# A change to a kernel

A Trainium2 kernel in raw Bass. Each change is traced through the code before it is run; then its result is given, and at the end why.

## The inputs

From the reference program:

~~~python
kernel_name = 'mk_gnn_resnorm_d4_gnn_r32_2d9e6f'
~~~

The reference program's inputs, by name, type and shape:

~~~text
x: float32 [50000, 48]
src: int32 [50000]
dst: int32 [50000]
edge_attr_40: float32 [50000, 40]
edge_weight: float32 [50000]
edge_weight1: float32 [50000, 1]
node_type_119: int32 [50000]
node_vec: float32 [50000]
L1_gnn_W1: float32 [48, 40]
L1_gnn_b1: float32 [48]
L1_gnn_W2: float32 [48, 48]
L1_gnn_b2: float32 [48]
L1_gnn_emb: float32 [119, 32]
L1_gnn_adaptW: float32 [32, 32]
L1_gnn_gamma: float32 [48]
L1_gnn_beta: float32 [48]
L2_gnn_W: float32 [48, 48]
L2_gnn_b: float32 [48]
L3_gnn_W: float32 [48, 48]
L3_gnn_b: float32 [48]
L3_gnn_gamma: float32 [48]
L3_gnn_beta: float32 [48]
~~~

## The kernel

This version passes the check below. Parts that the changes do not touch are left out, as marked.

~~~python
import concourse.bass as bass
from concourse import mybir
from contextlib import ExitStack
F32 = mybir.dt.float32
I32 = mybir.dt.int32
BF16 = mybir.dt.bfloat16
FP16 = mybir.dt.float16
ALU = mybir.AluOpType
ACT = mybir.ActivationFunctionType
AX = mybir.AxisListType
P = 128
N = 50000
H = 48
GE = 32
R = 40
NEL = 119
T = 392
FULL = N // P
REST = N - FULL * P
U = 8
IT = T // U
# ... lines 22 to 24 left out
TA = T + W
C0 = H + 1
C1 = H + 2
E0 = H + 1
K0 = H + 1 + GE
K1 = H + GE + 1
L = T
# ... lines 32 to 37 stand in the diff
EPS = 1e-5
AW = 6144
PI = 3.141592653589793
class Tally:
    def __init__(self, sem):
        self.sem, self.base, self.per, self.it, self.k = sem, 0, 0, 0, 0
# ... lines 44 to 56 left out
class Own:
    def __init__(self, eng, sem):
        self.eng, self.sem, self.k = eng, sem, 0
# ... lines 60 to 65 left out
    def renew(self):
        if self.k:
            self.eng.wait_ge(self.sem, self.k)
            self.eng.sem_clear(self.sem)
            self.k = 0
def is_reg(v):
    return not isinstance(v, int)
def wait(eng, sem, v):
    if is_reg(v) or v > 0:
        eng.wait_ge(sem, v)
def turns(eng, n, body):
    body(0)
    with eng.Fori(1, n - 1) as i:
# ... lines 79 to 84 left out
def segments(eng, body):
    for n, (a, b, w) in enumerate(SEGS):
        body(a, w, w)
        with eng.Fori(a + 1, b - 1) as i:
            body(i, w, w)
        body(b - 1, w, SEGS[n + 1][2] if n + 1 < len(SEGS) else None)
def build(nc, x, src, dst, attr, ew, ew1, ntype, nvec, W1, b1, W2, b2, emb, adaptW, gamma, beta,
          L2W, L2b, L3W, L3b, L3g, L3be, out):
    ctx = ExitStack()
    with ctx:
        def sb(name, shape, dt=F32):
            return ctx.enter_context(nc.sbuf_tensor(name, shape, dt))
        def sem(name):
            return ctx.enter_context(nc.semaphore(name))
# ... lines 99 to 102 left out
        tab2 = dram("tab2", (P * T, PARTS * H), BF16)
        tab3 = dram("tab3", (P * T, PARTS * H), BF16)
        aggs = [dram(f"agg{k}", (P * T + P, C1)) for k in range(TABLES)]
        srcrow = dram("srcrow", (T * P,))
        srcemb = dram("srcemb", (P, T * GE))
# ... lines 108 to 113 left out
        X = sb("X", [P, T, H])
        ACC = sb("ACC", [P, TA * C0])
        acc0 = ACC[:, :].rearrange("p (j c) -> p j c", c=C0)
        acc = acc0[:, :, 0:H]
        cols = sb("cols", [P, 5, T])
        dcol, scol, lcol, ecol, mcol = (cols[:, a, :] for a in range(5))
        relc = sb("relc", [P, T])
        wcol = sb("wcol", [P, T])
        gsrc = sb("gsrc", [P, T], I32)
        gdst = sb("gdst", [P, T], I32)
        base = sb("base", [1, T], I32)
        smax = sb("smax", [P, TA])
        ident = sb("ident", [P, P])
# ... lines 127 to 132 left out
        pcol = sb("pcol", [P, 8])
        trash, halfpi, epsc, valid = (pcol[:, a:a + 1] for a in (0, 2, 3, 4))
        idx = sb("idx", [P, 2, Q], I32)
        flag = sb("flag", [1, 1], I32)
# ... lines 137 to 144 left out
        EU = wsm[0:NEL, 192:256]
        b1c = wsm[0:H, 256:257]
        embT = wsm[0:GE, 257:257 + NEL]
        adT = wsm[0:GE, 376:408]
# ... lines 149 to 151 left out
        adraw = wsm[0:GE, 544:576]
        b1raw = wsm[0:1, 576:624]
        vecs = [wsm[:, 624 + 48 * a:672 + 48 * a] for a in range(5)]
        A1 = sb("A1", [P, AW])
# ... lines 156 to 163 stand in the diff
        sdi = sdi.bitcast(I32)
# ... lines 165 to 170 stand in the diff
        def cut(n):
            nonlocal o
            o += n
            assert o <= AW, o
            return A1[:, o - n:o]
        gat = cut(U * K1).rearrange("p (k c) -> p k c", k=U)
        gatb = gat.rearrange("p k c -> p (k c)")[:, 0:U * PARTS * H // 2].bitcast(BF16).rearrange(
            "p (k b c) -> p k b c", k=U, b=PARTS)
# ... lines 179 to 184 left out
        tmpi, tmpr = A1[:, S0 + 1024:S0 + 1024 + T].bitcast(I32), A1[:, S0 + 1536:S0 + 1536 + T]
# ... lines 186 to 188 left out
        resc = mcol
        att = [ACC[:, 160 * s:160 * s + 160].rearrange("p (k c) -> p k c", k=Q) for s in range(2)]
        vse = [ACC[:, 320 + 128 * s:448 + 128 * s].rearrange("p (k c) -> p k c", k=Q) for s in range(2)]
        attT = [ACC[0:R, 600 + 512 * s:1112 + 512 * s] for s in range(2)]
        hid = [ACC[0:H + 1, 1700 + 512 * s:2212 + 512 * s] for s in range(2)]
        msg = [ACC[:, 2800 + 200 * s:3000 + 200 * s].rearrange("p (k c) -> p k c", k=Q) for s in range(2)]
        osum = [ACC[:, 3200 + 200 * s:3400 + 200 * s].rearrange("p (k c) -> p k c", k=Q) for s in range(2)]
        eqm = [ACC[:, 3600 + 512 * s:4112 + 512 * s].rearrange("p (k c) -> p k c", k=Q) for s in range(2)]
        uv = ACC[:, 4700:4828].rearrange("p (k c) -> p k c", k=Q)
        m1 = ACC[:, 4900:5092].rearrange("p (k c) -> p k c", k=Q)
        m2 = ACC[:, 5100:5292].rearrange("p (k c) -> p k c", k=Q)
        adp = ACC[:, 5300:5304]
        qmu = ACC[:, 5304:5308]
        rank = ACC[:, 5308:5316].rearrange("p (g k) -> p g k", g=2)
        idf = ACC[:, 5316:5320]
        aload = [[ACC[:, 5400 + 700 * (4 * s + k):6100 + 700 * (4 * s + k)] for k in range(TABLES)] for s in range(2)]
        NCOL = CH * H
        ybuf, sbuf_, tbuf, ubuf = (A1[:, NCOL * a:NCOL * (a + 1)] for a in range(4))
        stg = [A1[:, 2800 + 1008 * s:3808 + 1008 * s].bitcast(BF16).rearrange("p (j b c) -> p j b c", b=PARTS, c=H)
# ... lines 208 to 220 left out
        psum = ctx.enter_context(nc.psum_tensor("psum", [P, 8, 512], F32))
# ... lines 222 to 232 left out
        r_go, r_zero, r_init, r_ld, r_use, r_pl, r_x, r_ix, r_st, r_q, r_bk, r_lm, r_ex, r_w, r_mm, r_df, r_dx, \
            r_new, r_sc, r_dv, r_mf, r_mx = (sem("r_" + n) for n in (
                "go", "zero", "init", "ld", "use", "pl", "x", "ix", "st", "q", "bk", "lm", "ex", "w", "mm", "df",
                "dx", "new", "sc", "dv", "mf", "mx"))
# ... lines 237 to 243 stand in the diff
        s_rowd = sem("s_rowd")
        s_tp = sem("s_tp")
# ... lines 246 to 252 stand in the diff
        s_dv = sem("s_dv")
        s_pl = sem("s_pl")
        s_tick = sem("s_tick")
        s_ask, s_ans = sem("s_ask"), sem("s_ans")
# ... lines 257 to 286 left out
        def in2(j):
            return is_reg(j) or 0 <= j < IT
        def pipeline(eng, body):
            for i in range(-2, 3):
                body(i)
            with eng.Fori(0, (IT - 5) // 2) as q:
# ... lines 293 to 298 left out
        def _(sp):
            def residual(r):
                sp.wait_ge(s_flag, 3)
                more = sp.value_load(flag[0:1, 0:1], min_val=0, max_val=T * P)
                with sp.If(more > 0):
                    sp.wait_ge(r_zero, r + 1)
                    with sp.Fori(0, NC) as c:
# ... lines 306 to 309 left out
                    with sp.Fori(1, NC) as c:
                        sp.wait_ge(r_use, c * 1 + NC * r)
                        sp.dma_start(rchunk, statev[:, bass.ds(c * (CH * CR), CH * CR)]).then_inc(r_ld, 16)
            sp.wait_ge(s_pad, 1)
            sp.dma_start(sdi[0:P - 1, :], dst[0:(P - 1) * L].rearrange("(p e) -> p e", e=L)).then_inc(s_scan, 16)
            sp.dma_start(sdi[P - 1:P, 0:LAST], dst[(P - 1) * L:N].rearrange("(a e) -> a e", a=1)).then_inc(s_scan, 16)
            lg = ew1.rearrange("e a -> (e a)")
            sp.dma_start(slog[0:P - 1, :], lg[0:(P - 1) * L].rearrange("(p e) -> p e", e=L)).then_inc(s_scan, 16)
            sp.dma_start(slog[P - 1:P, 0:LAST], lg[(P - 1) * L:N].rearrange("(a e) -> a e", a=1)).then_inc(s_scan, 16)
            sp.dma_start(RI[0:6, 0, 3, :], dst[384 * P:FULL * P].rearrange("(p e) -> p e", e=P)).then_inc(s_rows, 16)
            for a, arr in enumerate((dst, src, ew1.rearrange("e a -> (e a)"), ew, nvec)):
                to = RI[:, a] if a < 2 else RF[:, a]
                sp.dma_start(to[:, 0:3, :], arr[0:384 * P].rearrange("(b p e) -> p b e", b=3, e=P)).then_inc(s_rows, 16)
# ... lines 323 to 328 stand in the diff
                           (L2BD[2 * H:, 0:H], L2b.rearrange("(a n) -> a n", a=1)),
                           (L2BD[2 * H:, H:], L2b.rearrange("(a n) -> a n", a=1)),
                           (b1raw, b1.rearrange("(a n) -> a n", a=1))):
# ... lines 332 to 365 stand in the diff
                    for k in range(Q):
                        sp.wait_ge(s_ga[g * Q + k], it * 16 + 16)
                    sp.dma_start(srcemb[:, bass.ds(it * (U * GE) + g * Q * GE, Q * GE)].rearrange("p (k c) -> p k c", k=Q),
                                 gat[:, g * Q:(g + 1) * Q, E0:K0]).then_inc(s_vs[g], 16)
# ... lines 370 to 373 left out
            with sp.Fori(0, IT) as it:
                side0(it)
            residual(0)
            def out0(c):
                sp.wait_ge(s_n0, c * 1 + 1)
                sp.dma_start(tab1v[:, bass.ds(c * CH, CH), 0:H], X[:, bass.ds(c * CH, CH), :]).then_inc(s_t1, 16)
            turns(sp, NC, out0)
            def load1(it, last=False):
                for g in range(2):
                    n = it * 2 + g
                    tail = last and g == 1
                    wait(sp, s_at, n - 1)
                    wait(sp, s_rs, n - 1)
                    if tail:
                        r = FULL - (T - Q)
                        sp.dma_start(att[g][:, 0:r, :], attr[(T - Q) * P:FULL * P, :].rearrange("(k p) c -> p k c", p=P)).then_inc(s_al[g], 16)
                        sp.dma_start(att[g][0:REST, r, :], attr[FULL * P:N, :]).then_inc(s_al[g], 16)
                    else:
                        sp.dma_start(att[g], attr[bass.ds(n * (Q * P), Q * P), :].rearrange("(k p) c -> p k c", p=P)).then_inc(s_al[g], 16)
                    sp.dma_start(vse[g], srcemb[:, bass.ds(n * (Q * GE), Q * GE)].rearrange("p (k c) -> p k c", k=Q)).then_inc(s_al[g], 16)
                    sp.dma_start(drow[g], srcrow[bass.ds(n * (Q * P), Q * P)].partition_broadcast(P)).then_inc(s_al[g], 16)
# ... lines 395 to 399 left out
            with sp.Fori(1, IT - 1) as it:
# ... lines 401 to 404 left out
            def load_a(c, s):
                wait(sp, s_agg, c - 1)
# ... lines 407 to 413 left out
            with sp.Fori(0, NC // 2 - 1) as q:
# ... lines 415 to 426 left out
            def out3(c):
                sp.wait_ge(s_n3, c * 1 + 1)
                sp.dma_start(out[bass.ds(c * (CH * P), CH * P), :].rearrange("(j p) c -> p j c", p=P),
                             X[:, bass.ds(c * CH, CH), :]).then_inc(s_out, 16)
# ... lines 431 to 434 left out
            sp.dma_start(out[j * P:FULL * P, :].rearrange("(j p) c -> p j c", p=P), X[:, j:FULL, :]).then_inc(s_out, 16)
            sp.dma_start(out[FULL * P:N, :], X[0:REST, FULL, :]).then_inc(s_out, 16)
# ... lines 437 to 439 left out
        def _(pool):
            own = Tally(s_pl)
            def link(ins):
                pool.wait_ge(s_pl, own.add(ins))
            def tick(v):
                if is_reg(v):
                    pool.sem_inc(s_tick)
            link(pool.memset(ident[:, :], 0.0))
            link(pool.affine_select(out=ident[:, :], in_=ident[:, :], compare_op=ALU.not_equal, fill=1.0,
# ... lines 449 to 453 left out
            link(pool.iota(pcol[:, 6:7], [[1, 1]], base=0, channel_multiplier=1, allow_small_or_imprecise_dtypes=True))
            link(pool.iota(trash, [[1, 1]], base=P * T, channel_multiplier=1, allow_small_or_imprecise_dtypes=True))
            pool.memset(ones[:, :], 1.0).then_inc(s_const, 1)
            rows_read = [own.value()]
            def indices(index, it, g, round_):
                if round_ or is_reg(it) or it > 0:
                    for k in range(Q):
                        pool.wait_ge(s_ga[g * Q + k], it * 16 + 16 * IT * round_)
                tick(it)
                pool.tensor_copy(idx[:, g, :], index[:, bass.ds(it * U + g * Q, Q)]).then_inc(s_pl, 1)
            def gathers(table, to, it, g, free, ahead):
                free()
                pool.wait_ge(s_pl, it * 2 + g + 1 + rows_read[0])
                tick(it)
# ... lines 468 to 472 left out
            def all_gathers(table, to, round_, free):
                def body(it):
                    for g in range(2):
                        n = (it, 1) if g == 0 else (it + 1, 0)
                        more = is_reg(it) or n[0] < IT
# ... lines 478 to 482 left out
            def residual(r, table):
                pool.wait_ge(s_flag, 3)
                more = pool.value_load(flag[0:1, 0:1], min_val=0, max_val=T * P)
                with pool.If(more > 0):
# ... lines 487 to 490 left out
                    def body(i):
                        n = i + T * r
                        wait(pool, r_sc, n * 16)
                        pool.tensor_copy(idx[:, 0, 0:1], gsrc[:, bass.ds(i, 1)]).then_inc(r_pl, 1)
                        pool.wait_ge(r_pl, n + 1)
                        tick(i)
# ... lines 497 to 500 left out
                        tick(i)
                        pool.indirect_dma_start(rst, None, states[:, :],
                                                bass.IndirectOffsetOnAxis(ap=idx[:, 1, 0:1], axis=0)).then_inc(r_st, 16)
                        pool.wait_ge(r_new, n + 1)
                        tick(i)
# ... lines 506 to 511 stand in the diff
            def free0(it, g):
                n = it * 2 + g
                if is_reg(it) or it > 0:
                    pool.wait_ge(s_vs[g], it * 16)
                    pool.wait_ge(s_mm[0], n * 1 - 1)
                    tick(it)
# ... lines 518 to 521 left out
            def free1(it, g):
                n = it * 2 + g
                if is_reg(it) or it > 0:
                    pool.wait_ge(s_ms, n * 1 - 1)
                    tick(it)
            def scatter(it, g):
# ... lines 528 to 530 left out
                for k in range(Q):
                    wait(pool, s_sc[(1 - g) * Q + k], it * 16 + 16 * g)
                tick(it)
                for k in range(Q):
                    if k == Q // 2:
                        pool.wait_ge(s_oc, n * 2 + 2)
                        tick(it)
# ... lines 538 to 552 left out
            with pool.Fori(1, IT - 1) as it:
# ... lines 554 to 556 left out
            for layer in range(1, 3):
# ... lines 558 to 562 left out
                def free2(it, g):
                    n = it * 2 + g
                    if is_reg(it) or it > 0:
                        pool.wait_ge(s_mm[layer], n * 1 - 1)
                        tick(it)
# ... lines 568 to 570 left out
        def _(act):
            def tick(v):
                if is_reg(v):
                    act.sem_inc(s_tick)
# ... lines 575 to 581 left out
            def emb_out(m, s):
                act.wait_ge(s_zm, m * 1 + 1)
                if is_reg(m) or m > 1:
                    act.wait_ge(s_zs[s], 16 * (m - s))
                ps = psum[:, s, :].rearrange("p (t c) -> p t c", c=2 * GE)
                act.copy(st0[s][:, :, E0:K0], ps[:, :, 0:GE])
                act.copy(stu[s][:, :, 0:GE], ps[:, :, GE:2 * GE]).then_inc(s_ze, 1)
# ... lines 589 to 693 left out
            def nodes2(i):
                js = bass.ds((i - 2) * U, U)
                if in2(i - 2):
                    act.wait_ge(s_pa, i + NC - 1)
                    wait(act, s_t3, (i - 2) * 16)
                    tick(i)
                    act.copy(stg[0][:, 0:U, 0, :], acc[:, js, :]).then_inc(s_pb, 1)
                if in2(i + 1):
                    act.wait_ge(s_ntp, i + 2)
                    wait(act, s_nmm, i + 1)
# ... lines 704 to 707 left out
                if in2(i - 1):
                    act.wait_ge(s_ntp2, i)
                    wait(act, s_nmm2, i - 1)
                    act.copy(hT2, psum[0:2 * H, 2, :]).then_inc(s_ncp2, 1)
                if in2(i):
# ... lines 713 to 715 left out
                    act.copy(X[:, bass.ds(i * U, U), :], v3(x2buf, U)).then_inc(s_nx, 1)
            pipeline(act, nodes2)
            def squares3(q):
                for s in range(2):
                    c = q * 2 + s
                    act.wait_ge(s_bs, c + 1 + NC)
                    if is_reg(q) or q > 0:
                        act.wait_ge(s_bm, c - 1 + NC)
                    tick(c)
                    act.activation(v3(sqrs[s]), acc[:, bass.ds(c * CH, CH), :], ACT.Square).then_inc(s_bq, 1)
            turns(act, NC // 2, squares3)
            answer(ybuf[:, 0:H], tbuf[:, 0:H], ACT.Sqrt, bias=epsc, scale=1.0 / N)
# ... lines 728 to 731 left out
        def _(pe):
            tile = [slice(k * P, (k + 1) * P) for k in range(U)]
            def tick(v):
                if is_reg(v):
                    pe.sem_inc(s_tick)
            def residual(r):
                pe.wait_ge(s_flag, 3)
                more = pe.value_load(flag[0:1, 0:1], min_val=0, max_val=T * P)
                with pe.If(more > 0):
                    def body(i):
                        n = i + T * r
                        pe.wait_ge(r_q, n + 1)
                        tick(i)
                        mm = pe.matmul(psum[:, 0, 0:P], ones[:, :], rdk, start=True, stop=True)
                        if r == 0:
                            mm = pe.matmul(psum[:, 0, P:2 * P], ones[:, :], rdl, start=True, stop=True)
                        mm.then_inc(r_bk, 1)
                        pe.wait_ge(r_w, n + 1)
                        tick(i)
# ... lines 751 to 754 left out
            for k, of in enumerate((sdst[:, 0:1], sdst[:, L - 1:L], smx[:, 0:1], smx[:, L - 1:L])):
                t = pe.transpose(psum[0:1, 7, k * P:(k + 1) * P], of, ident[:, :])
            t.then_inc(s_sb, 1)
            pe.wait_ge(s_sg, 2)
            for k in range(2):
                t = pe.transpose(psum[:, 6, k:k + 1], seg[2][:, k::2], ident[0:1, 0:1])
            t.then_inc(s_sb, 1)
            pe.wait_ge(s_w, 16 * 16)
            pe.transpose(psum[0:R, 0, 0:H], w1raw, ident[0:H, 0:H])
            pe.transpose(psum[0:H, 0, 64:64 + H], w2raw, ident[0:H, 0:H])
            pe.transpose(psum[0:H, 0, 128:128 + H], l2raw, ident[0:H, 0:H])
            pe.transpose(psum[0:GE, 0, 192:192 + GE], adraw, ident[0:GE, 0:GE])
            pe.transpose(psum[0:GE, 0, 256:256 + NEL], EU[:, 0:GE], ident[0:NEL, 0:NEL])
            pe.transpose(psum[0:H, 0, 400:401], b1raw, ident[0:1, 0:1]).then_inc(s_tp, 1)
            pe.wait_ge(s_cp, 1)
            pe.matmul(psum[0:NEL, 0, 0:GE], embT, adT, start=True, stop=True).then_inc(s_tp, 1)
            pe.wait_ge(s_rowf, 1)
            for a in range(5):
                for b in range(4):
                    n = P if b < 3 else U
                    t = pe.transpose(psum[:, 1 + a, b * P:b * P + n], RF[0:n, a, b, :], ident[0:n, 0:n])
                t.then_inc(s_tp, 1)
            pe.wait_ge(s_cp, 7)
            pe.wait_ge(s_flag, 1)
            pe.matmul(psum[:, 6, 0:T], ones[0:1, :], tmpc[0:1, :], start=True, stop=True).then_inc(s_bb, 1)
            pe.wait_ge(s_flag, 2)
# ... lines 781 to 797 stand in the diff
                n = P if b < 3 else U
                t = pe.transpose(psum[:, 4, b * P:b * P + n], wrw[0:n, b, :], ident[0:n, 0:n])
            t.then_inc(s_wt, 1)
            def group0(it, g, W):
                n = it * 2 + g
                wait(pe, s_cm[0], n - 1)
                for k in range(Q):
                    pe.wait_ge(s_oh[0], it * U + g * Q + k + 1)
                    pe.wait_ge(s_ga[g * Q + k], it * 16 + 16)
                    for w in range(W):
                        at = ((k % 2) * W + w) * C0
                        mm = pe.matmul(psum[:, 2 * g + k // 2, at:at + C0], oneh0[:, g * Q + k, tile[w]],
                                       gat[:, g * Q + k, 0:C0], start=True, stop=True)
                mm.then_inc(s_mm[0], 1)
# ... lines 812 to 816 left out
            def hidden1(it, g):
                n = it * 2 + g
                pe.wait_ge(s_al[g], it * 48 + 48 if is_reg(it) or it < IT - 1 or g == 0 else it * 48 + 64)
                wait(pe, s_ac, n - 1)
                wait(pe, s_oc, n * 2 - 2)
                tick(it)
                for k in range(Q):
                    t = pe.transpose(psum[0:R, g, tile[k]], att[g][:, k, :], ident[:, :])
                t.then_inc(s_at, 1)
                pe.wait_ge(s_ac, n * 1 + 1)
                wait(pe, s_si, n - 1)
                tick(it)
                pe.matmul(psum[0:H, 2 + g, :], W1T, attT[g], start=True, stop=True).then_inc(s_hd, 1)
            def gates1(it, g):
                n = it * 2 + g
                pe.wait_ge(s_si, n * 1 + 1)
                wait(pe, s_ms, n - 1)
                for k in range(Q):
                    mm = pe.matmul(psum[:, 4 + g, k * H:(k + 1) * H], hid[g][:, tile[k]], W2T, start=True, stop=True)
                mm.then_inc(s_gt, 1)
            def equal1(it, g):
# ... lines 838 to 840 left out
                for k in range(Q):
                    h, at = k // 2, k % 2 * C1
                    mm = pe.matmul(psum[:, 6 * (1 - h) + g, at:at + C1], eqm[g][:, k, :], msg[g][:, k, :], start=True, stop=True)
                    if k % 2:
                        mm.then_inc(s_os, 1)
            def body1(it):
# ... lines 847 to 849 left out
                if is_reg(it) or it < IT - 1:
                    hidden1(it + 1, 0)
                equal1(it, 1)
                if is_reg(it) or it < IT - 1:
# ... lines 854 to 858 left out
            def sum1(q):
                for s in range(2):
# ... lines 861 to 864 left out
                    for h in range(2):
                        half = slice(h * CH // 2 * C1, (h + 1) * CH // 2 * C1)
                        for k in range(TABLES):
                            mm = pe.matmul(psum[:, 2 * s + h, 0:CH // 2 * C1], ident[:, :], aload[s][k][:, half],
                                           start=k == 0, stop=k == TABLES - 1)
                    mm.then_inc(s_agg, 1)
            turns(pe, NC // 2, sum1)
            for layer in range(1, 3):
                def group2(it, g, W):
                    n = it * 2 + g
                    wait(pe, s_cm[layer], n - 1)
                    for k in range(Q):
                        pe.wait_ge(s_oh[layer], it * U + g * Q + k + 1)
                        pe.wait_ge(s_ga[g * Q + k], it * 16 + 16 + 16 * IT * (1 + layer))
                        for w in range(W):
# ... lines 880 to 883 left out
                            for b in range(PARTS):
                                mm = pe.matmul(psum[:, 2 * g + k // 2, at:at + H], oneh[:, g * Q + k, tile[w]],
                                               gatb[:, g * Q + k, b, :], start=b == 0, stop=b == PARTS - 1)
                    mm.then_inc(s_mm[layer], 1)
# ... lines 888 to 894 left out
                def flip(buf, bank, done):
                    for k in range(U // 2):
                        t = pe.transpose(psum[0:2 * H, bank, tile[k]], buf[:, 2 * k * H:2 * (k + 1) * H], ident[:, :])
                    t.then_inc(done, 1)
                def times(to, wgt, bank, done):
                    for k in range(U // 2):
                        mm = pe.matmul(psum[:, bank, 2 * k * H:2 * (k + 1) * H], to[:, tile[k]], wgt, start=True, stop=True)
                    mm.then_inc(done, 1)
                def nodes2(i):
                    if in2(i + 1):
                        pe.wait_ge(s_na, i + 2)
                        wait(pe, s_ncp, i + 1)
                        tick(i)
                        flip(r2buf, 0, s_ntp)
                    if in2(i - 1):
                        pe.wait_ge(s_na2, i)
                        wait(pe, s_ncp2, i - 1)
                        tick(i)
                        flip(x2buf, 2, s_ntp2)
                    if in2(i + 1):
                        pe.wait_ge(s_ncp, i + 2)
                        wait(pe, s_nrd, i + 1)
                        times(hT, L2BD, 4, s_nmm)
                    if in2(i - 1):
                        pe.wait_ge(s_ncp2, i)
                        wait(pe, s_nrd2, i - 1)
# ... lines 921 to 923 left out
            def colsum(bank, c, rows, first=False, last=False):
                for h in range(2):
                    mm = pe.matmul(psum[:, bank, 0:NCOL // 2], ones[:, :], rows(h), start=first and h == 0,
                                   stop=last and h == 1)
                return mm
            def sums3(c):
                pe.wait_ge(s_bs, c + 1)
                tick(c)
                colsum(0, c, lambda h: acc[:, bass.ds(c * CH + h * (CH // 2), CH // 2), :],
                       not is_reg(c) and c == 0, not is_reg(c) and c == NC - 1).then_inc(s_bm, 1)
            turns(pe, NC, sums3)
            def squares3(q):
                for s in range(2):
                    c = q * 2 + s
                    pe.wait_ge(s_bq, c + 1)
                    colsum(1, c, lambda h: sqrs[s][:, h * NCOL // 2:(h + 1) * NCOL // 2],
                           not is_reg(c) and c == 0, not is_reg(c) and c == NC - 1).then_inc(s_bm, 1)
            turns(pe, NC // 2, squares3)
        @block.vector
        def _(dve):
            own = Own(dve, s_dv)
            V = nc.vector
            def link(ins):
                dve.wait_ge(s_dv, own.add(ins))
            def note(ins):
                own.add(ins)
            def tick(v):
                if is_reg(v):
                    dve.sem_inc(s_tick)
            def sync():
                dve.wait_ge(s_dv, own.value())
            note(V.memset(RI[:, :, 3, :], -1))
            note(V.memset(RF[:, 2:5, 3, :], 0.0))
            note(V.memset(W2T, 0.0))
# ... lines 958 to 968 stand in the diff
            note(V.memset(halfpi, PI / 2.0))
            note(V.memset(epsc, EPS))
            link(V.memset(valid, 0.0))
            V.memset(pcol[0:64, 4:5], 1.0).then_inc(s_pad, 1)
            note(V.memset(pcol[64:64 + REST - 64, 4:5], 1.0))
# ... lines 974 to 978 left out
            def longest(to, pen, fwd, val):
                n = val.shape[-1]
                link(V.tensor_tensor_scan(fwd, pen, val, -BIG, ALU.add, ALU.max))
                note(V.tensor_copy(to[:, 0:1], fwd[:, n - 1:n]))
# ... lines 983 to 986 left out
            note(V.tensor_tensor(sbwd[:, 0:L - 1], sdst[:, 1:L], sdst[:, 0:L - 1], ALU.is_lt))
            same(spen, sdst)
            link(V.scalar_tensor_tensor(sbwd[:, 0:L - 1], sdst[:, 1:L], 1.0, sbwd[:, 0:L - 1], ALU.add, ALU.mult))
            link(V.tensor_reduce(viol, sbwd[:, 0:L - 1], AX.X, ALU.max))
            longest(sbwd, spen, sfwd, slog)
            link(V.tensor_copy(smx, sbwd[:, ::-1]))
            dve.sem_inc(s_sg)
            dve.wait_ge(s_sb, 1)
            for k in range(2):
                note(V.tensor_copy(seg[k].rearrange("a (p t) -> a t p", t=2),
# ... lines 997 to 1000 left out
            link(V.tensor_reduce(violr, seg[2][:, 0:255], AX.X, ALU.max))
# ... lines 1002 to 1005 left out
            dve.sem_inc(s_sg)
# ... lines 1007 to 1011 left out
            V.tensor_tensor(sfwd, slog, smx, ALU.subtract).then_inc(s_ask, 1)
# ... lines 1013 to 1016 left out
            note(V.tensor_copy(W1T, psum[0:R, 0, 0:H]))
            note(V.tensor_copy(W2T[0:H, :], psum[0:H, 0, 64:64 + H]))
            note(V.tensor_copy(L2BD[0:H, 0:H], psum[0:H, 0, 128:128 + H]))
            note(V.tensor_copy(adT, psum[0:GE, 0, 192:192 + GE]))
            note(V.tensor_copy(b1c, psum[0:H, 0, 400:401]))
            V.tensor_copy(embT, psum[0:GE, 0, 256:256 + NEL]).then_inc(s_cp, 1)
# ... lines 1023 to 1028 stand in the diff
            dve.wait_ge(s_cp, 7)
            link(V.tensor_scalar(tmpc[0:1, :], dcol[0:1, :], 0.0, float(N - 1), ALU.max, ALU.min))
            link(V.tensor_copy(tmpi[0:1, :], tmpc[0:1, :]))
            link(V.tensor_scalar(base[:, :], tmpi[0:1, :], 7, None, ALU.arith_shift_right))
            V.tensor_scalar(tmpc[0:1, :], base[:, :], float(P), None, ALU.mult).then_inc(s_flag, 1)
            dve.wait_ge(s_bb, 1)
            link(V.tensor_tensor(relc[:, :], dcol, psum[:, 6, 0:T], ALU.subtract))
            link(V.tensor_scalar(tmpc[:, :], relc[:, :], 0.0, None, ALU.is_ge))
            for a, b, w in SEGS:
                js = slice(a * U, b * U)
                note(V.scalar_tensor_tensor(tmpd[:, js], relc[:, js], float(w * P), tmpc[:, js], ALU.is_lt, ALU.mult))
# ... lines 1040 to 1042 left out
            link(V.tensor_reduce(flagr[:, :], tmpc[:, :], AX.X, ALU.max))
# ... lines 1044 to 1046 left out
            link(V.tensor_reduce(flagf[:, 0:1], psum[0:1, 7, 0:P], AX.X, ALU.max))
# ... lines 1048 to 1052 left out
            link(V.tensor_scalar(relc[:, :], relc[:, :], noks[:, 1:2], None, ALU.subtract))
# ... lines 1054 to 1057 left out
                link(V.tensor_scalar(to[:, :], tmpi[:, :], 7, None, ALU.arith_shift_right))
                link(V.tensor_scalar(tmpi[:, :], tmpi[:, :], P - 1, None, ALU.bitwise_and))
                link(V.scalar_tensor_tensor(to[:, :], tmpi[:, :], float(T), to[:, :], ALU.mult, ALU.add))
            V.tensor_copy(tmpc[:, 0:1], dcol[:, 0:1]).then_inc(s_prep, 1)
# ... lines 1062 to 1080 stand in the diff
                emb_oh(q * 2, 0)
                emb_oh(q * 2 + 1, 1)
            emb_oh(IT - 1, 0)
            dve.wait_ge(s_wt, 1)
            link(V.tensor_copy(wcol[:, :], psum[:, 4, 0:T]))
# ... lines 1086 to 1091 stand in the diff
            dve.wait_ge(s_zs[1], 32 * (IT // 2))
            note(V.memset(ACC[:, :], 0.0))
            sync()
            dve.sem_inc(s_acz)
            def residual(r):
                more = V.value_load(flag[0:1, 0:1], min_val=0, max_val=T * P)
                with dve.If(more > 0):
# ... lines 1099 to 1102 left out
                    def link(ins):
                        dve.wait_ge(r_dv, mine.add(ins))
# ... lines 1105 to 1107 left out
                    dve.sem_inc(r_zero)
                    dve.sem_inc(r_go)
                    def body(i):
# ... lines 1111 to 1114 left out
                        wait(dve, r_sc, n * 16)
                        tick(i)
                        link(V.tensor_scalar(rc[0], key, 0.0, None, ALU.is_ge))
                        link(V.tensor_scalar(rc[1], gdst[:, one], trash, None, ALU.subtract))
                        link(V.tensor_tensor(rc[2], rc[0], rc[1], ALU.mult))
                        link(V.tensor_scalar(idx[:, 1, 0:1], rc[2], trash, None, ALU.add))
                        dve.sem_inc(r_ix)
                        link(V.tensor_scalar(rdk, ident[:, :], key, None, ALU.mult))
                        if r == 0:
                            link(V.tensor_scalar(rdl, ident[:, :], lcol[:, one], None, ALU.mult))
                        dve.sem_inc(r_q)
                        dve.wait_ge(r_bk, n + 1)
                        link(V.tensor_scalar(req, psum[:, 0, 0:P], key, None, ALU.is_equal))
                        link(V.tensor_tensor_reduce(out=rjunk, in0=req, in1=tril[:, :], scale=1.0, scalar=0.0,
                                                    op0=ALU.mult, op1=ALU.add, accum_out=rc[3]))
                        link(V.tensor_scalar(rc[4], rc[3], 0.0, None, ALU.is_equal))
# ... lines 1131 to 1133 left out
                        if r == 0:
                            link(V.tensor_scalar(rt1, psum[:, 0, 0:P], key, -BIG, ALU.not_equal, ALU.mult))
                            tick(i)
                            link(V.tensor_tensor_reduce(out=rjunk, in0=rt1, in1=psum[:, 0, P:2 * P], scale=1.0,
                                                        scalar=-BIG * 8, op0=ALU.add, op1=ALU.max, accum_out=rc[5]))
                            link(V.tensor_tensor(rc[6], lcol[:, one], rc[5], ALU.subtract))
                            dve.sem_inc(r_lm)
                            dve.wait_ge(r_ex, n + 1)
                            link(V.tensor_scalar(rw[:, 0:H], gat[:, 0, 0:H], rw[:, H:H + 1], None, ALU.mult))
                        else:
                            if is_reg(i):
                                tick(i)
                            link(V.tensor_tensor(rw[:, 0:H], gatb[:, 0, 0, :], gatb[:, 0, 1, :], ALU.add))
                            link(V.tensor_tensor(rw[:, 0:H], rw[:, 0:H], gatb[:, 0, 2, :], ALU.add))
                        dve.sem_inc(r_w)
                        dve.wait_ge(r_st, n * 16 + 16)
                        if r == 0:
# ... lines 1151 to 1153 left out
                            dve.sem_inc(r_df)
# ... lines 1155 to 1165 left out
                        dve.sem_inc(r_new)
# ... lines 1167 to 1170 left out
                    def merge(c):
# ... lines 1172 to 1176 left out
                        else:
# ... lines 1178 to 1181 left out
                            dve.sem_inc(r_mf)
# ... lines 1183 to 1190 left out
                        dve.sem_inc(r_use)
# ... lines 1192 to 1200 left out
            def edges(layer):
                def produce(it, g, W):
# ... lines 1203 to 1205 left out
                    for k in range(Q):
                        i = it * U + g * Q + k
                        if layer == 0:
                            V.tensor_scalar(oneh0[:, g * Q + k, 0:W * P], iota[:, 0:W * P], relc[:, bass.ds(i, 1)],
                                            wcol[:, bass.ds(i, 1)], ALU.is_equal, ALU.mult).then_inc(s_oh[0], 1)
                        else:
                            V.tensor_scalar(oneh[:, g * Q + k, 0:W * P], iota[:, 0:W * P], relc[:, bass.ds(i, 1)], None,
                                            ALU.is_equal).then_inc(s_oh[layer], 1)
                def combine(it, g, W, js):
# ... lines 1215 to 1222 left out
                    dve.sem_inc(s_cm[layer])
# ... lines 1224 to 1248 left out
            def norm(y, sq, sm, to, c, n=CH, free=None):
# ... lines 1250 to 1255 left out
                V.tensor_tensor(v3(y, n), v3(y, n), bc(sm[0], n), ALU.subtract).then_inc(s_cen, 1)
                yield
                dve.wait_ge(s_sq, c + 1)
                V.tensor_reduce(sm[1][:, 0:n], v3(sq, n), AX.X, ALU.add).then_inc(s_var, 1)
# ... lines 1260 to 1291 left out
            def norm0(c, s, norm_done):
                yield from norm(rows_[s], sqrs[s], sums0[s], X[:, bass.ds(c * CH, CH), :], c)
                dve.sem_inc(s_n0)
# ... lines 1295 to 1319 left out
            dve.sem_inc(s_acz)
            def group1(it, g):
                n = it * 2 + g
                sl = [slice(k * P, (k + 1) * P) for k in range(Q)]
                dve.wait_ge(s_al[g], it * 48 + 48 if is_reg(it) or it < IT - 1 or g == 0 else it * 48 + 64)
                wait(dve, s_os, n * 2 - 2)
# ... lines 1326 to 1329 left out
                dve.sem_inc(s_eq)
# ... lines 1331 to 1341 left out
                if is_reg(it):
                    dve.sem_inc(s_tick)
# ... lines 1344 to 1346 left out
                dve.sem_inc(s_rs)
# ... lines 1348 to 1353 left out
                dve.sem_inc(s_ms)
# ... lines 1355 to 1360 left out
            def chain1(q, s):
# ... lines 1362 to 1379 left out
                dve.sem_inc(s_sum)
# ... lines 1381 to 1396 left out
                V.tensor_tensor(v3(y), X[:, js, :], bc(sm[5]), ALU.mult).then_inc(s_pa, 1)
                yield
                dve.wait_ge(s_pb, c + 1)
                V.tensor_tensor(v3(y), v3(y), stg[s][:, :, 0, :], ALU.subtract).then_inc(s_pc, 1)
                yield
                dve.wait_ge(s_pd, c + 1)
                V.tensor_tensor(stg[s][:, :, 2, :], v3(y), stg[s][:, :, 1, :], ALU.subtract).then_inc(s_n1, 1)
# ... lines 1404 to 1420 left out
            def rows2(j):
# ... lines 1422 to 1428 left out
                wait(dve, s_ntp, j)
# ... lines 1430 to 1434 left out
                dve.sem_inc(s_na)
            def table3(j):
# ... lines 1437 to 1442 left out
                dve.sem_inc(s_nrd2)
                dve.sem_inc(s_pa)
                dve.wait_ge(s_pb, j + NC + 1)
                tick(j)
                V.tensor_tensor(v3(pbuf, U), acc[:, js, :], stg[0][:, 0:U, 0, :], ALU.subtract).then_inc(s_pc, 1)
                yield
                dve.wait_ge(s_pd, j + NC + 1)
                V.tensor_tensor(stg[0][:, 0:U, 2, :], v3(pbuf, U), stg[0][:, 0:U, 1, :], ALU.subtract).then_inc(s_n2, 1)
            def norm2(j):
                js = bass.ds(j * U, U)
                dve.wait_ge(s_nmm, j + 1)
                wait(dve, s_nx, j)
# ... lines 1455 to 1459 left out
                dve.sem_inc(s_nrd)
                yield from norm(n2buf, sbuf_, sums[0], v3(x2buf, U), j + 3 * NC, U,
                                free=lambda: wait(dve, s_ntp2, j))
                dve.sem_inc(s_na2)
# ... lines 1464 to 1471 left out
            def zero3(c, v):
# ... lines 1473 to 1476 left out
                dve.sem_inc(s_bs)
# ... lines 1478 to 1505 left out
            def chain3(c, s):
# ... lines 1507 to 1519 left out
                dve.sem_inc(s_n3)
# ... lines 1521 to 1543 left out
~~~

## The check

Each version is built for the chip and then run in the instruction-level simulator with its race detector on. The run must end, and the outputs must be finite and agree with the reference within bounds. A version can fail by a data race, a semaphore race, a deadlock, NaN or inf, wrong values, a read of memory that it has not written, or a refusal by the build. The simulator fills memory that was never written with NaN and refuses most reads of bytes that still belong to an earlier tile. The race detector takes semaphore waits and drains, with what follows from them, as order. Queue order serves between TensorE's matmuls and transposes, except in the row-tile case below; on another engine it does not order a compute instruction's write after an earlier compute instruction's read, whatever the distance. It also counts as data races, when nothing orders them, two engines on one PSUM bank and 32-partition quadrant, reads included; two matmuls from different row tiles of one tiling mode into one bank and quadrant; and two Pool instructions in which different Q7 cores both read or both write the same 16 partitions, the cores being counted from each operand's start partition. A wait on an engine's compute instruction covers its earlier compute instructions. Most reads of SBUF or PSUM bytes last written under another tensor's name are refused, padding included.

## Change 1, to the kernel above

~~~diff
--- before.py
+++ after.py
@@ -32,6 +32,9 @@
 LAST = N - (P - 1) * L
 TABLES = 4
 CH = 14
+ZC = 512
+ZR = T * P // ZC
+XC = 64
 NC = T // CH
 BIG = 2.0 ** 120
 PARTS = 3
@@ -156,8 +159,7 @@
         idxs = sb("idxs", [P, 2, Q], I32)
         RI = ACC[:, 0:1024].bitcast(I32).rearrange("p (a b e) -> p a b e", a=2, b=4)
         RF = ACC[:, 1024:3584].rearrange("p (a b e) -> p a b e", a=5, b=4)
-        zb = [ACC[0:NEL, 4096 + 1024 * s:5120 + 1024 * s].bitcast(I32) for s in range(2)]
-        zoh = [ACC[0:NEL, 6144 + 1024 * s:7168 + 1024 * s] for s in range(2)]
+        zoh = [ACC[0:NEL, 6144 + 512 * s:6656 + 512 * s].bitcast(BF16) for s in range(2)]
         st0 = [ACC[:, 8192 + 648 * s:8840 + 648 * s].rearrange("p (t c) -> p t c", t=U) for s in range(2)]
         stu = [ACC[:, 9600 + 264 * s:9864 + 264 * s].rearrange("p (t c) -> p t c", t=U) for s in range(2)]
         sdi, sdst, slog, spen, sfwd, sbwd, smx = (ACC[:, 10240 + 400 * a:10240 + 400 * a + L] for a in range(7))
@@ -165,6 +167,11 @@
         wrw = ACC[:, 13312:13824].rearrange("p (b e) -> p b e", b=4)
         seg = [ACC[0:1, 13824 + 256 * a:14080 + 256 * a] for a in range(5)]
         nmx = ACC[:, 15360:15362]
+        zri = ACC[0:ZR, 15400:15912].bitcast(I32)
+        zrb = ACC[0:ZR, 15920:16176].bitcast(BF16)
+        identb = ACC[:, 16180:16244].bitcast(BF16)
+        EUb = ACC[0:NEL, 16250:16346].bitcast(BF16).rearrange("p (b c) -> p b c", b=PARTS)
+        EUr = ACC[0:NEL, 16350:16414]
         viol = ACC[:, 15364:15365]
         violr = ACC[0:1, 15368:15369]
         o = 0
@@ -237,7 +244,8 @@
         s_const = sem("s_const")
         s_pad = sem("s_pad")
         s_rows = sem("s_rows")
-        s_x = sem("s_x")
+        s_x = [sem(f"s_x{k}") for k in range(T // XC + 1)]
+        s_zr, s_eu, s_zb = sem("s_zr"), sem("s_eu"), sem("s_zb")
         s_w = sem("s_w")
         s_bd = sem("s_bd")
         s_rowf = sem("s_rowf")
@@ -246,7 +254,6 @@
         s_cp = sem("s_cp")
         s_bb = sem("s_bb")
         s_flag = sem("s_flag")
-        s_zl = [sem(f"s_zl{s}") for s in range(2)]
         s_zo, s_zm, s_ze, s_zx = sem("s_zo"), sem("s_zm"), sem("s_ze"), sem("s_zx")
         s_zs = [sem(f"s_zs{s}") for s in range(2)]
         s_prep = sem("s_prep")
@@ -323,6 +330,9 @@
                 if a:
                     sp.dma_start(to[0:6, 3, :], arr[384 * P:FULL * P].rearrange("(p e) -> p e", e=P)).then_inc(s_rows, 16)
                 sp.dma_start(to[6:7, 3, 0:REST], arr[FULL * P:N].rearrange("(a e) -> a e", a=1)).then_inc(s_rows, 16)
+            r = N // ZC
+            sp.dma_start(zri[0:r, :], ntype[0:r * ZC].rearrange("(p e) -> p e", e=ZC)).then_inc(s_zr, 16)
+            sp.dma_start(zri[r:r + 1, 0:N - r * ZC], ntype[r * ZC:N].rearrange("(a e) -> a e", a=1)).then_inc(s_zr, 16)
             for to, of in ((w1raw, W1), (w2raw, W2), (l2raw, L2W), (adraw, adaptW),
                            (EU[:, 0:GE], emb), (L3BD[0:H, 0:H], L3W), (L3BD[H:2 * H, H:2 * H], L3W),
                            (W2T[H:H + 1, :], b2.rearrange("(a n) -> a n", a=1)),
@@ -332,34 +342,30 @@
                 sp.dma_start(to, of).then_inc(s_w, 16)
             for a, v in enumerate((gamma, beta, L3b, L3g, L3be)):
                 sp.dma_start(vecs[a], v.partition_broadcast(P)).then_inc(s_w, 16)
-            sp.dma_start(X[:, 0:FULL, :], x[0:FULL * P, :].rearrange("(j p) c -> p j c", p=P)).then_inc(s_x, 16)
-            sp.dma_start(X[0:REST, FULL, :], x[FULL * P:N, :]).then_inc(s_x, 16)
+            def load_x(k):
+                a, b = k * XC, min((k + 1) * XC, FULL)
+                sp.dma_start(X[:, a:b, :], x[a * P:b * P, :].rearrange("(j p) c -> p j c", p=P)).then_inc(s_x[k], 16)
+                if b == FULL:
+                    sp.dma_start(X[0:REST, FULL, :], x[FULL * P:N, :]).then_inc(s_x[k], 16)
+            load_x(0)
+            load_x(1)
             sp.wait_ge(s_cp, 1)
             sp.dma_start(L2BD[H:2 * H, H:], L2BD[0:H, 0:H]).then_inc(s_bd, 16)
             sp.wait_ge(s_rowf, 1)
             v = srcrow.rearrange("(t e) -> t e", e=P)
             sp.dma_start(v[0:384, :].rearrange("(b p) e -> p b e", b=3), RF[:, 1, 0:3, :]).then_inc(s_rowd, 16)
             sp.dma_start(v[384:T, :], RF[0:U, 1, 3, :]).then_inc(s_rowd, 16)
-            def load_z(m, s):
-                n = min(U * P, N - U * P * (IT - 1)) if (not is_reg(m) and m == IT - 1) else U * P
-                wait(sp, s_zo, m - 1)
-                sp.dma_start(zb[s][:, 0:n], ntype[bass.ds(m * (U * P), n)].partition_broadcast(NEL)).then_inc(s_zl[s], 16)
             def store_z(m, s):
                 sp.wait_ge(s_ze, m * 1 + 1)
-                sp.wait_ge(s_zx, m * 1 + 1)
+                sp.wait_ge(s_zx, m * 2 + 2)
                 sp.dma_start(tab0v[:, bass.ds(m * U, U), :], st0[s]).then_inc(s_zs[s], 16)
                 sp.dma_start(tab1v[:, bass.ds(m * U, U), H:K1], stu[s]).then_inc(s_zs[s], 16)
-            sp.wait_ge(s_pad, 2)
-            load_z(0, 0)
-            load_z(1, 1)
-            with sp.Fori(0, IT // 2 - 1) as q:
-                load_z(q * 2 + 2, 0)
-                store_z(q * 2, 0)
-                load_z(q * 2 + 3, 1)
-                store_z(q * 2 + 1, 1)
-            load_z(IT - 1, 0)
-            store_z(IT - 3, 0)
-            store_z(IT - 2, 1)
+            for k in range(T // XC):
+                if k:
+                    load_x(k + 1)
+                with sp.Fori(k * 4, k * 4 + 4) as q:
+                    store_z(q * 2, 0)
+                    store_z(q * 2 + 1, 1)
             store_z(IT - 1, 0)
             def side0(it):
                 for g in range(2):
@@ -506,6 +512,25 @@
                         pool.indirect_dma_start(states[:, :], bass.IndirectOffsetOnAxis(ap=idxs[:, 0, 0:1], axis=0),
                                                 rnew, None).then_inc(r_sc, 16)
                     turns(pool, T, body)
+            def rows_in(m, s):
+                if is_reg(m) or m > 1:
+                    pool.wait_ge(s_zs[s], 16 * (m - s))
+                    tick(m)
+                pool.tensor_copy(st0[s][:, :, 0:H], X[:, bass.ds(m * U, U), :]).then_inc(s_zx, 1)
+                pool.tensor_copy(stu[s][:, :, GE], mcol[:, bass.ds(m * U, U)]).then_inc(s_zx, 1)
+            pool.wait_ge(s_cp, 7)
+            pool.wait_ge(s_pad, 2)
+            pool.wait_ge(s_x[0], 16)
+            rows_in(0, 0)
+            rows_in(1, 1)
+            for k in range(T // XC):
+                if k:
+                    pool.wait_ge(s_x[k], 16)
+                with pool.Fori(max(k * 4, 1), k * 4 + 4) as q:
+                    rows_in(q * 2, 0)
+                    rows_in(q * 2 + 1, 1)
+            pool.wait_ge(s_x[T // XC], 32)
+            rows_in(IT - 1, 0)
             pool.wait_ge(s_prep, 1)
             pool.wait_ge(s_zs[0], 32 * (IT // 2 + 1))
             pool.wait_ge(s_zs[1], 32 * (IT // 2))
@@ -781,17 +806,35 @@
             pe.transpose(psum[0:1, 7, 0:P], flagr[:, :], ident[:, :]).then_inc(s_bb, 1)
             pe.wait_ge(s_flag, 3)
             pe.matmul(psum[:, 6, 400:401], ones[0:1, :], flagn[:, :], start=True, stop=True).then_inc(s_bb, 1)
+            def types(m):
+                for h in range(2):
+                    wait(pe, s_zo, m * 2 + h - 1)
+                    tick(m)
+                    pe.matmul(psum[0:NEL, 2 + h, :], identb[0:ZR, bass.ds(m * 2 + h, 1)].to_broadcast([ZR, NEL]), zrb,
+                              start=True, stop=True).then_inc(s_zb, 1)
             def emb_mm(m, s):
-                pe.wait_ge(s_zo, m * 1 + 1)
+                pe.wait_ge(s_zo, m * 2 + 2)
                 wait(pe, s_ze, m - 1)
                 for k in range(U):
-                    mm = pe.matmul(psum[:, s, k * 2 * GE:(k + 1) * 2 * GE], zoh[s][:, tile[k]], EU, start=True, stop=True)
+                    for b in range(PARTS):
+                        mm = pe.matmul(psum[:, s, k * 2 * GE:(k + 1) * 2 * GE], zoh[s][:, tile[k]], EUb[:, b, :],
+                                       start=b == 0, stop=b == PARTS - 1)
                 mm.then_inc(s_zm, 1)
+            pe.wait_ge(s_eu, 1)
+            types(0)
+            types(1)
             emb_mm(0, 0)
+            types(2)
             emb_mm(1, 1)
-            with pe.Fori(1, IT // 2) as q:
+            with pe.Fori(1, IT // 2 - 1) as q:
+                types(q * 2 + 1)
                 emb_mm(q * 2, 0)
+                types(q * 2 + 2)
                 emb_mm(q * 2 + 1, 1)
+            types(IT - 2)
+            emb_mm(IT - 3, 0)
+            types(IT - 1)
+            emb_mm(IT - 2, 1)
             emb_mm(IT - 1, 0)
             pe.wait_ge(s_wd, 48)
             for b in range(4):
@@ -958,11 +1001,10 @@
             link(V.memset(bd[:, :], 0.0))
             note(V.memset(sdi, -1))
             link(V.memset(slog, 0.0))
+            link(V.memset(zri, 0))
             V.memset(X[:, FULL:T, :], 0.0).then_inc(s_pad, 1)
             for s in range(2):
                 note(V.memset(st0[s][:, :, H], 1.0))
-            note(V.memset(zb[0], 0))
-            note(V.memset(zb[1], 0))
             note(V.memset(zero[:, :], 0.0))
             note(V.memset(oneb[:, :], 1.0))
             note(V.memset(smax[:, :], -BIG))
@@ -1023,6 +1065,15 @@
             sync()
             dve.wait_ge(s_tp, 2)
             V.tensor_copy(EU[:, GE:2 * GE], psum[0:NEL, 0, 0:GE]).then_inc(s_cp, 1)
+            dve.wait_ge(s_cp, 2)
+            dve.wait_ge(s_zr, 32)
+            note(V.tensor_copy(zrb, zri))
+            note(V.tensor_copy(identb, ident[:, :]))
+            link(V.tensor_copy(EUb[:, 0, :], EU))
+            link(V.tensor_tensor(EUr, EU, EUb[:, 0, :], ALU.subtract))
+            link(V.tensor_copy(EUb[:, 1, :], EUr))
+            link(V.tensor_tensor(EUb[:, 2, :], EUr, EUb[:, 1, :], ALU.subtract))
+            dve.sem_inc(s_eu)
             for a in range(5):
                 dve.wait_ge(s_tp, 3 + a)
                 V.tensor_copy(cols[:, a, :], psum[:, 1 + a, 0:T]).then_inc(s_cp, 1)
@@ -1062,19 +1113,12 @@
             link(V.scalar_tensor_tensor(tmpd[:, :], ecol, -1.0, ecol, ALU.mult, ALU.max))
             V.tensor_scalar(tmpd[:, :], tmpd[:, :], 6.0, None, ALU.min).then_inc(s_ask, 1)
             def emb_oh(m, s):
-                own.renew()
-                dve.wait_ge(s_zl[s], 8 * (m - s) + 16)
                 wait(dve, s_zm, m - 1)
-                V.tensor_scalar(zoh[s], zb[s], pcol[0:NEL, 6:7], None, ALU.is_equal).then_inc(s_zo, 1)
-                if is_reg(m) or m > 1:
-                    dve.wait_ge(s_zs[s], 16 * (m - s))
-                    if is_reg(m):
-                        dve.sem_inc(s_tick)
-                note(V.tensor_copy(st0[s][:, :, 0:H], X[:, bass.ds(m * U, U), :]))
-                note(V.tensor_copy(stu[s][:, :, GE], mcol[:, bass.ds(m * U, U)]))
-                own.renew()
-                dve.sem_inc(s_zx)
-            dve.wait_ge(s_x, 32)
+                for h in range(2):
+                    dve.wait_ge(s_zb, m * 2 + h + 1)
+                    tick(m)
+                    V.tensor_scalar(zoh[s][:, h * ZC:(h + 1) * ZC], psum[0:NEL, 2 + h, :], pcol[0:NEL, 6:7], None,
+                                    ALU.is_equal).then_inc(s_zo, 1)
             emb_oh(0, 0)
             emb_oh(1, 1)
             with dve.Fori(1, IT // 2) as q:
@@ -1086,6 +1130,7 @@
             dve.wait_ge(s_ans, 1)
             link(V.tensor_scalar(tmpc[:, :], tmpc[:, :], 0.5, 0.5, ALU.mult, ALU.add))
             link(V.scalar_tensor_tensor(ecol, ecol, 6.0, tmpc[:, :], ALU.is_lt, ALU.mult))
+            dve.wait_ge(s_zx, 2 * IT)
             link(V.tensor_copy(resc, tmpr))
             dve.wait_ge(s_rowd, 32)
             dve.wait_ge(s_zs[0], 32 * (IT // 2 + 1))
~~~

### Trace

1. The diff, in order.
   - Constants: ZC=512, ZR=392·128/512=98, XC=64.
   - `zb` goes. `zoh` becomes two bf16 buffers at ACC words 6144 and 6656.
   - New ACC views: `zri`, `zrb`, `identb`, `EUb`, `EUr`.
   - Semaphores: `s_x` becomes a list of 7, `s_zr`, `s_eu`, `s_zb` are new, `s_zl` goes.
   - SP: two `zri` loads, X in chunks, `load_z` gone, `store_z` waits for `s_zx` at m*2+2, and the `s_pad` 2 wait is gone.
   - Pool: `rows_in` copies X and `mcol` into `st0`/`stu`.
   - PE: `types` into banks 2 and 3, `emb_mm` in three bf16 parts.
   - DVE: `zri` memset, bf16 splits, a new `emb_oh`, and a wait on `s_zx` before `resc`.

2. Space in ACC. `zri` is 15400:15912 (512 int32). `zrb` is 15920:16176 (256 words, 512 bf16). `identb` takes 64 words from 16180. `EUb` takes 96 words from 16250, which is 3·64 bf16. `EUr` is 16350:16414. ACC holds at least 392·49=19208 words. The printed neighbours end at 15104 (`seg`) and 15369 (`nmx`, `viol`, `violr`). Each `zoh` has 1024 bf16 in 512 words, enough for tile[0..7]. None of the printed neighbours overlap.

3. Who writes `zri` before it is read? `link(V.memset(zri, 0))` completes before the X memset, which raises `s_pad` to 1. SP waited for `s_pad` 1 before all these loads. r=97: rows 0..96 are full, and row 97 takes 50000-49664=336 elements, with the rest zero. Both loads raise `s_zr`, and DVE waits for the full 32. Node types are small integers compared against the NEL=119 partition numbers, so bf16 holds them exactly.

4. `identb` and `EUb`. EU's left half arrives by DMA. PE waits for `s_w` at 256 before transposing it, and DVE waits for `s_tp` 2. The right half is written with `s_cp` reaching 2, and DVE waits for that before the split. The same PE transposes read `ident`, so its Pool writes come before DVE's copy. Each dependent split is linked. The first link's total also takes in the noted `zrb` and `identb` copies, so `s_eu` follows all of them. PE waits for `s_eu` before `types(0)`. Three bf16 parts carry about 24 bits of the table, so the precision holds.

5. Does `types` select the right row? The stationary operand is column 2m+h of the identity, repeated over 119 columns, with K=98. Its product with `zrb` gives row 2m+h on every output partition. At m=48, h=1 the column is 97, inside 98. The output is 119 partitions by 512 fp32, one bank. Both operands are bf16 in SBUF, starting at partition 0. The zero column step is an element step along the partition, the kind the access pattern encodes. The Trainium skill (TensorE) gives fast weight load only as an automatic mode for 128 columns, so 119 asks nothing special. A register offset in 2-byte units meets element alignment.

6. Banks 2 and 3. They earlier held column transposes, which DVE copies out, and PE passes `s_cp` 7 first. Use i=2m+h reuses the bank of i-2, and the wait `m * 2 + h - 1` equals i-1, meaning read i-2 is complete. DVE waits for `s_zb` at i+1 before reading. Trip m=1: h=0 waits for 1, h=1 waits for 2. Trip m=20: 39 and 40. Last, m=48: 95 and 96. PE and DVE therefore never meet in one bank here. ACT stays in banks 0 and 1.

7. Could PE and DVE block each other? PE order: types 0, types 1, mm 0, types 2, mm 1. types(1) needs `s_zo` 2, which DVE gives after types(0). mm(0) needs 2. types(2) needs 3 and 4, which `emb_oh(1)` supplies with no positive `s_zm` wait. mm(1) needs 4. Loop q=1: types(3) needs 5 and 6. `emb_oh(2)` needs `s_zm` 1 and `s_zb` 6, both available. mm(2) needs 6. types(4) needs 8, `emb_oh(3)` needs `s_zm` 2, which mm(1) gave. q ends at 22: types 45 and 46, mm 44 and 45. The tail gives types 47, mm 46, types 48, mm 47, mm 48. All 49 appear once with the right parity. The cycle advances.

8. `zoh` reuse: `emb_oh(m)` waits for `s_zm` m-1, so mm(m-2) has finished with that slot. `emb_mm` waits for `s_zo` 2m+2, both halves. It also waits for `s_ze` m-1, so ACT has read bank s. Within the bank, each k group's three matmuls finish before the next `start`. The Trainium skill (PSUM) says `first_mm` clears bits, not data, so finished groups stay.

9. X chunks. load_x(k) covers 64k to min(64k+64, 390): 0:64, 320:384, then 384:390 plus 80 rows at column 390. Pool in block k uses m from 8k to 8k+7, columns 64k to 64k+63, after `s_x[k]` at 16. m=48 waits for `s_x[6]` at 32, both DMAs. SP issues chunks 0 and 1 first and chunk k+1 on entering block k, so chunk k is issued before SP needs block k's rows. The zero padding at 390:392 precedes the REST load through `s_pad` 1. The separate semaphores avoid partial counts from several DMAs in flight.

10. `rows_in` and `store_z`. Slot s has had (m-s)/2 earlier stores of 32 each, total 16(m-s), which is the wait. For m=2 it is 32, for m=48 it is 768. Store m cannot be issued before `s_zx` 2m+2, so the count is unambiguous. SP lost its `s_pad` 2 wait, which ordered the 1.0 column of `st0`. Pool waits for `s_pad` 2 and SP waits for Pool's `s_zx`, so that order survives. ACT writes columns 49:81, Pool writes 0:48, separate bytes. All Pool operands start at partition 0, so each core keeps its own 16 partitions.

11. `mcol`. Pool reads it after `s_cp` 7, the last column copy. DVE overwrites it only at `resc`, behind `s_zx` 98=2·49. Pool has finished reading X there too. Left-out DVE lines could in principle touch `mcol`, but no printed line does.

12. Removed `own.renew()` calls: the new `emb_oh` adds nothing to `s_dv`, so `own.k` remains consistent for later links. Pool's new copies leave `s_pl` alone, so `rows_read` is still right. The final ACC memset waits for all `s_zs`, which follow `s_ze`, `s_zm` and every `types` read. Pool in its loops needs only SP, PE, DVE and ACT work that does not need later Pool work.

13. Forecast: no fault is found. The riskiest new accesses are the `types` writes into banks DVE reads, closed by `wait(pe, s_zo, m * 2 + h - 1)` and `dve.wait_ge(s_zb, m * 2 + h + 1)`. Some doubt remains over how the builder takes the register-offset broadcast as weights. The version is expected to pass.

Verdict before the run: it passes the check (chance of passing: 83 in 100).

### Result

The version passed the check. It also gave the right result on a Trainium2 chip.

## Why change 1 passed

A near version failed with a data race:

~~~text
RaceCondition: Single-core race (core 0)
WRITE(cols) without proper synchronization with prior op READ(cols) which is Pool instruction #109, but this WRITE is only synchronized with Pool instructions through #107.
Prior Instruction I-1106 :  PL TensorCopy out=[dt.float32@ACC_set+9896:[[19404, 128], [33, 8]]] in=[dt.float32@cols_set:R[Pool_tmp_1111][[1960, 128], [1, 8]]]  update:S[s_zx]++1
Current Instruction I-6441 : DVE TensorCopy wait:S[s_dv]>=88 out=[dt.float32@cols_set+1568:[[1960, 128], [1, 392]]] in=[dt.float32@A1_set+2184:[[6144, 128], [1, 392]]]  update:S[s_dv]++1
~~~

From that version to this one:

~~~diff
--- before.py
+++ after.py
@@ -1131,4 +1131,5 @@
             link(V.tensor_scalar(tmpc[:, :], tmpc[:, :], 0.5, 0.5, ALU.mult, ALU.add))
             link(V.scalar_tensor_tensor(ecol, ecol, 6.0, tmpc[:, :], ALU.is_lt, ALU.mult))
+            dve.wait_ge(s_zx, 2 * IT)
             link(V.tensor_copy(resc, tmpr))
             dve.wait_ge(s_rowd, 32)
~~~

It holds because every Pool read of `mcol` ends before DVE overwrites it. The change moved the `stu` column copy from DVE to Pool. `resc = mcol`, so `link(V.tensor_copy(resc, tmpr))` rewrites the same columns. `dve.wait_ge(s_zx, 2 * IT)` waits for 98, the count of both copies in all 49 trips.

The near version lacks only that line. Its message fits: the write `cols_set+1568` is column set 4 (4·392), `mcol`. The read's output `ACC_set+9896` is 9600+264+32, the GE column of `stu[1]`.

The message shows that the other waits fall short. As far as the printed lines tell, `s_wt` follows `emb_mm(48)`, which needs `s_ze` 47, so `emb_out(46)` and its wait for `s_zs[0]` 736. That covers stores up to m=44, hence `s_zx` 90. By those lines the unordered reads are m=45 to 48. The left-out lines around `s_ans` and `s_wd` could move that bound. The named read goes into `stu[1]` at a register offset, so its m is odd: 45 if the bound holds, two Pool instructions past #107. The message prints no m. The `s_zs` waits stand after the write.

Before the change DVE made these copies and `own.renew()` waited for them. The deciding rule, that a write needs a wait covering an earlier read on another engine, comes from the message; the skill's overview calls unsynchronised access a real hazard. The version also gave the right result on a chip; the near version's chip behaviour is not run.

The trace in hindsight. The forecast was right. Step 11 decided it: it named the Pool read of `mcol`, the overwrite at `resc` and the wait for 98=2·49, which the near run confirms as needed. It did not work out how far the other waits reach. Step 13 ranked the PSUM banks as riskiest, and those are closed too by the lines it quotes. Step 4 rests on left-out lines for the order of Pool's `ident` writes; step 11 on left-out DVE lines; step 12 on the left-out bodies of `Own` and `Tally`. The doubt over the register-offset broadcast as weights is settled for both the build and the chip by this result.

To carry over. When a copy moves from one engine to another, look for later overwrites of its source under any alias, and check that a wait there covers the last trip's read and not merely the trips implied by other semaphores.
